# A change to a kernel

A Trainium2 kernel in raw Bass. Each change is traced through the code before it is run; then its result is given, and at the end why.

## The inputs

From the reference program:

~~~python
kernel_name = 'mk_gnn_resnorm_d1_gnn_r8_0c96a6'
_drawn_inputs = setup_inputs
def setup_inputs(seed: int=0):
    np.random.seed(seed)
    _w = jnp.asarray
    def _rec_inputs():
        import jax
        import jax.numpy as jnp
        _gk = jax.random.key(seed)
        x = -0.0006008 + 1.001 * jax.random.normal(jax.random.fold_in(_gk, 1), (6250, 128), jnp.float32)
        src = jax.random.randint(jax.random.fold_in(_gk, 2), (200000,), 0, 6250, jnp.int32)
        dst = jax.random.randint(jax.random.fold_in(_gk, 3), (200000,), 0, 6250, jnp.int32)
        _o = jnp.argsort(dst, stable=True)
        src = src[_o]
        dst = dst[_o]
        edge_type_65 = jax.random.randint(jax.random.fold_in(_gk, 12), (200000,), 0, 65, jnp.int32)
        return (x, src, dst, edge_type_65)
    x, src, dst, edge_type_65 = _rec_inputs()
    def _L0_gnn_setup():
        import jax, jax.numpy as jnp
        import numpy as np
        EPS = 1e-05
        key = jax.random.key(seed)
        ks = jax.random.split(key, 10)
        N, E, F_IN, F_OUT, R = (2500, 80000, 128, 128, 65)
        x = jax.random.normal(ks[0], (N, F_IN), dtype=jnp.float32)
        edge_index = jax.random.randint(ks[1], (2, E), 0, N, dtype=jnp.int64)
        edge_type = jax.random.randint(ks[2], (E,), 0, R, dtype=jnp.int64)
        s = 1.0 / np.sqrt(F_IN)
        W_rel = jax.random.normal(ks[3], (R, F_IN, F_OUT), dtype=jnp.float32) * s
        W_root = jax.random.normal(ks[4], (F_IN, F_OUT), dtype=jnp.float32) * s
        bias = jax.random.normal(ks[5], (F_OUT,), dtype=jnp.float32) * s
        W_res = jax.random.normal(ks[6], (F_IN, F_OUT), dtype=jnp.float32) * s
        b_res = jax.random.normal(ks[7], (F_OUT,), dtype=jnp.float32) * s
        gamma = jnp.ones((F_OUT,), dtype=jnp.float32)
        beta = jnp.zeros((F_OUT,), dtype=jnp.float32)
        return {'x': x, 'edge_index': edge_index, 'edge_type': edge_type, 'W_rel': W_rel, 'W_root': W_root, 'bias': bias, 'W_res': W_res, 'b_res': b_res, 'gamma': gamma, 'beta': beta}
    _L0_gnn_all = _L0_gnn_setup()
    _L0_gnn_in = {k: v for k, v in _L0_gnn_all.items() if k in ('W_rel', 'W_root', 'bias', 'W_res', 'b_res', 'gamma', 'beta')}
    del _L0_gnn_all
    return {'x': x, 'src': src, 'dst': dst, 'edge_type_65': edge_type_65, 'L0_gnn_W_rel': _L0_gnn_in['W_rel'], 'L0_gnn_W_root': _L0_gnn_in['W_root'], 'L0_gnn_bias': _L0_gnn_in['bias'], 'L0_gnn_W_res': _L0_gnn_in['W_res'], 'L0_gnn_b_res': _L0_gnn_in['b_res'], 'L0_gnn_gamma': _L0_gnn_in['gamma'], 'L0_gnn_beta': _L0_gnn_in['beta']}
def setup_inputs(seed=0):
    import zlib
    import numpy as np
    out = dict(_drawn_inputs(seed))
    spreads = {'L0_gnn_gamma': (1.0, 0.2), 'L0_gnn_beta': (0.0, 0.1)}
    factors = {}
    for name, (base, spread) in spreads.items():
        noise = np.random.default_rng([zlib.crc32(name.encode()), seed]).standard_normal(out[name].shape)
        drawn = base * np.exp(spread * noise) if base else spread * noise
        out[name] = jnp.asarray(drawn.astype(out[name].dtype))
    for name, factor in factors.items():
        out[name] = (out[name] * factor).astype(out[name].dtype)
    return out
~~~

## The kernel

This version passes the check below. Parts that the changes do not touch are left out, as marked.

~~~python
from contextlib import ExitStack
import concourse.bass as bass
from concourse import mybir
import numpy as np
F32 = mybir.dt.float32
F32R = mybir.dt.float32r
BF16 = mybir.dt.bfloat16
F16 = mybir.dt.float16
I32 = mybir.dt.int32
ALU = mybir.AluOpType
ACT = mybir.ActivationFunctionType
AX = mybir.AxisListType
ENG = mybir.EngineType
P = 128
GC = 16
TC = 128
SLOTS = 6
WIN = 72
HALO = 64
SB = 16
RING = 18
NOH = 10
NPS = 6
CMAX = 12
PE_CMP = 70
DVE_CMP = 76
DVE_SUM = 94
DVE_W = 96
WARM = 20
DROWS = 3
PE_ROWS = 108
DVE_COLS = 114
PE_OFFS = 116
DVE_OFFS = 122
SCALE = 27720.0
EPS = 1e-5
CLAMPED = "the offsets are clamped to the aggregation region when they are made"
def ceil_div(a, b):
    return -(-a // b)
def gnn(nc, x, src, dst, et, w_rel, w_root, bias, w_res, b_res, gamma, beta, out):
    N, F = x.shape
    E = src.shape[0]
    R = w_rel.shape[0]
    assert F == P and w_rel.shape[1] == P and w_rel.shape[2] == P
    NCH = ceil_div(E, P)
    ELAST = E - (NCH - 1) * P
    G = ceil_div(NCH, GC)
    NPAIR = G // 2
    NTL = ceil_div(NCH, TC)
    NR = NCH - (NTL - 1) * TC
    GT = TC // GC
    GLAST = ceil_div(NR, GC)
    assert G % 2 == 0 and NTL >= 2 and NPAIR >= 3 and 0 < ELAST < P
    W6 = SLOTS * R
    OW = (SLOTS + 1) * R + 1
    GN = WIN + SLOTS
    PREG = 2 * GN * R
    XT = N // P
    NREM = N - XT * P
    assert XT % 4 == 0 and 0 < NREM
    XPIECE = XT // 4
    NROOT = XT // 4 + 1
    IW = OW // 3
    assert OW == 3 * IW
    HB = 2 * IW
    NBLK = ceil_div(N, HB)
    HW = 2 * HALO + P
    EW = HALO + P
    GK = 2048
    NGK = E // GK
    GREM = E - NGK * GK
    assert ELAST == HALO and HALO % SB == 0
    NT = ceil_div(N, P)
    NLAST = N - (NT - 1) * P
    BG = 7
    assert BG - DROWS == 4
    NB = NT // BG
    assert NB * BG == NT and NB > 3
    BNC = 250
    assert N % BNC == 0
    EARLY = N // BNC - 1
    LAST_G = 2 * (NPAIR - 1)
    xtab = nc.dram_tensor("xtab", (N, 2 * F), F32, kind="Internal").ap()
    hinit = nc.dram_tensor("hinit", (P, N), F32, kind="Internal").ap()
    def last_of_group(c):
        return c % GC == GC - 1 or c == NCH - 1
    def pair_len(p):
        return min(2 * GC, NCH - p * 2 * GC)
    def row_loads(t):
        return 8 + 5 * t if t < NTL - 1 else 8 + 5 * (NTL - 2) + 7
    with ExitStack() as ctx:
        def sb(name, shape, dt):
            return ctx.enter_context(nc.sbuf_tensor(name, shape, dt))
        def pb(name, shape, dt):
            return ctx.enter_context(nc.psum_tensor(name, shape, dt))
        def sem(name):
            return ctx.enter_context(nc.semaphore(name))
        wsb = sb("wsb", [P, R * F], F32)
        agg = sb("agg", [P, 2 * PREG], F32)
        H = sb("H", [P, N + WIN], F32)
        xg = [sb(f"xg{s}", [P, 2 * F], F32R) for s in range(RING)]
        onehot = [sb(f"onehot{s}", [P, OW], F32R) for s in range(NOH)]
        srcr = sb("srcr", [P, P], I32)
        dsth = sb("dsth", [P, HW], I32)
        eth = sb("eth", [P, HW], I32)
        prod = sb("prod", [P, HW], F32)
        rel = sb("rel", [P, HW], F16)
        same = sb("same", [P, SB * EW], BF16)
        identb = sb("identb", [P, P], BF16)
        ncnt = sb("ncnt", [P, P], F32)
        vrow = sb("vrow", [P, P], F32)
        rrow = sb("rrow", [P, P], F32)
        segr = sb("segr", [P, P], F32)
        srcf = sb("srcf", [P, P], F32)
        move = sb("move", [P, P], F32)
        carry = sb("carry", [P, P], F32)
        low = sb("low", [P, P], F32)
        wide = sb("wide", [P, P], F32)
        lastm = sb("lastm", [P, P], F32)
        vT = [sb(f"vT{s}", [P, TC], F32) for s in range(2)]
        segT = [sb(f"segT{s}", [P, TC], F32) for s in range(2)]
        srcT = [sb(f"srcT{s}", [P, TC], I32) for s in range(2)]
        offrow = [sb(f"offrow{s}", [1, TC], I32) for s in range(2)]
        brow = sb("brow", [1, NTL * GT], I32)
        lastg = sb("lastg", [P, NTL * GT], F32)
        NFL = 2 * NTL + NTL * GT
        flags = sb("flags", [P, NFL + 1], F32)
        flag = sb("flag", [1, 1], I32)
        tcol = sb("tcol", [P, 12], F32)
        xT = sb("xT", [P, 512], F32)
# ... lines 131 to 140 left out
        iota3 = sb("iota3", [P, 3, IW + 1], F32)
        dpad = sb("dpad", [1, P], I32)
        dend = sb("dend", [P, 1], I32)
        cols = sb("cols", [P, 16], F32)
        bst = sb("bst", [P, N // BNC, 6], F32)
        NS = 3
# ... lines 147 to 151 left out
        XST = (XT + 1) * 2 * F
        pieces = agg[:, 0:XST].rearrange("p (t f) -> p t f", f=2 * F)
        stage = agg[:, 0:XST].bitcast(F32R).rearrange("p (t f) -> p t f", f=2 * F)
        xnat = agg[:, XST:XST + (XT + 1) * F].rearrange("p (t f) -> p t f", f=F)
        assert XST + (XT + 1) * F <= 2 * PREG and XST >= PREG
        rest = agg[:, XST + (XT + 1) * F:2 * PREG]
        xin = agg[:, PREG:PREG + NT * P].rearrange("p (t f) -> p t f", f=F)
        oo = [agg[:, PREG + (NT + s * BG) * P:PREG + (NT + (s + 1) * BG) * P].rearrange("p (t f) -> p t f", f=F)
              for s in range(2)]
        assert (NT + 2 * BG) * P <= PREG
        gdst = agg[:, 0:GK].bitcast(I32)
        get = agg[:, GK:2 * GK].bitcast(I32)
        gkeys = agg[:, 2 * GK:3 * GK]
        gjunk = agg[:, 3 * GK:4 * GK]
        assert 4 * GK <= PREG
        gint = srcr[:, 0:3]
        gcol = tcol
# ... lines 169 to 180 left out
        NCMP = 2 * HALO // SB
        CNT_PAIR = PE_CMP // (2 * GC)
        TURN_PAIR = PE_ROWS // (2 * GC)
        tally = tb[CNT_PAIR % 2]
        turn = tb[TURN_PAIR % 2]
        assert TC % (4 * GC) == 0 and SB % 8 == 0
        assert DVE_CMP > PE_CMP and DVE_CMP % (2 * GC) > 10 and DVE_SUM // (2 * GC) == CNT_PAIR
        assert PE_CMP + 2 * NCMP <= DVE_SUM and DVE_OFFS // (2 * GC) == TURN_PAIR and PE_ROWS % (2 * GC) > 10
        def pair_of_count(t):
            return (t - 1) * TC // (2 * GC) + CNT_PAIR
        def pair_of_turn(t):
            return (t - 1) * TC // (2 * GC) + TURN_PAIR
        rows_in = sem("rows_in")
        x_in = [sem(f"x_in{s}") for s in range(5)]
# ... lines 195 to 199 left out
        hi_rdy = sem("hi_rdy")
        lo_rdy = sem("lo_rdy")
        tab_out = sem("tab_out")
        rows_rdy = sem("rows_rdy")
        identb_rdy = sem("identb_rdy")
        cmp_rdy = sem("cmp_rdy")
        cmp_used = sem("cmp_used")
        count_rdy = sem("count_rdy")
        raw_free = sem("raw_free")
        turn_ps = sem("turn_ps")
        colsT_rdy = sem("colsT_rdy")
        offc_rdy = sem("offc_rdy")
        off_ps = sem("off_ps")
        offs_rdy = sem("offs_rdy")
        oh_rdy = sem("oh_rdy")
        gath = [sem(f"gath{s}") for s in range(RING)]
        agg_ps = sem("agg_ps")
        evac = sem("evac")
        root_tr = sem("root_tr")
        root_xT = sem("root_xT")
        root_ps = sem("root_ps")
        root_h = sem("root_h")
        hinit_out = sem("hinit_out")
        trans_ps = sem("trans_ps")
        h_add = sem("h_add")
        h_tmp = sem("h_tmp")
        bn_step = sem("bn_step")
        dstep = sem("dstep")
        bad_rdy = sem("bad_rdy")
        bad_ps = sem("bad_ps")
        flag_rdy = sem("flag_rdy")
        g_hin = sem("g_hin")
# ... lines 232 to 261 left out
        def rows_ps(b, t):
            return last_banks[2 * (b % NS) + t // 4][:, t % 4 * P:(t % 4 + 1) * P]
        def col(c, n=1):
            return cols[:, c:c + n]
        def tc(c):
            return tcol[:, c:c + 1]
        def colvec(a):
            return a.rearrange("(p a) -> p a", a=1)
        def registers(ap, engine, hi):
            return nc.values_load_multi_w_load_instructions(
                ap, engines=[engine], min_val=0, max_val=hi, skip_runtime_bounds_check_because=CLAMPED)[1]
        def both_paths(eng, fast, general):
            eng.wait_ge(flag_rdy, 1)
            bad = eng.value_load(flag[0:1, 0:1], min_val=0, max_val=P)
            with eng.If(bad == 0):
                fast()
            with eng.Else():
                general()
        def each_chunk(eng, one_chunk):
            with eng.Fori(0, NCH - 1) as i:
                one_chunk(i, P)
            one_chunk(NCH - 1, ELAST)
        GMM = ceil_div(R, 4)
        def agg_group(g):
            base, n = (g // 2 % 2) * PREG, (g % 2) * GN
            return agg[:, base:base + PREG].rearrange("f (r n) -> f n r", r=R)[:, n:n + GN, :]
        @block.sync
        def _(sp):
            def load_rows(t):
                a, n = t * TC * P, TC * P
                def rows(vec, lo, hi):
                    return vec[lo:hi].rearrange("(c e) -> c e", e=P)
                if t == 0:
                    sp.dma_start(dend[:], dst[E - 1:E].rearrange("(a e) -> a e", a=1).to_broadcast([P, 1])).then_inc(rows_in, 16)
                if t < NTL - 1:
                    sp.dma_start(srcr[:], rows(src, a, a + n)).then_inc(rows_in, 16)
                    for tile, vec in ((dsth, dst), (eth, et)):
                        if t == 0:
                            sp.dma_start(tile[0:1, HALO:P], vec[0:HALO].rearrange("(a e) -> a e", a=1)).then_inc(rows_in, 16)
                            sp.dma_start(tile[1:TC, 0:P], rows(vec, HALO, n - HALO)).then_inc(rows_in, 16)
                        else:
                            sp.dma_start(tile[:, 0:P], rows(vec, a - HALO, a - HALO + n)).then_inc(rows_in, 16)
                        sp.dma_start(tile[:, P:HW], rows(vec, a + HALO, a + HALO + n)).then_inc(rows_in, 16)
                    return
                m = NR - 1
                b = a + m * P
                sp.dma_start(srcr[0:m, :], rows(src, a, b)).then_inc(rows_in, 16)
                sp.dma_start(srcr[m:m + 1, 0:ELAST], src[b:E].rearrange("(a e) -> a e", a=1)).then_inc(rows_in, 16)
                for tile, vec in ((dsth, dst), (eth, et)):
                    sp.dma_start(tile[0:NR, 0:P], rows(vec, a - HALO, E)).then_inc(rows_in, 16)
                    sp.dma_start(tile[0:m, P:HW], rows(vec, a + HALO, E)).then_inc(rows_in, 16)
                sp.dma_start(dsth[m:m + 1, P:HW], dpad[0:1, :]).then_inc(rows_in, 16)
            sp.wait_ge(cleared, 3)
            load_rows(0)
            for q in range(4):
                lo, hi = q * XPIECE, (q + 1) * XPIECE
# ... lines 318 to 320 left out
            sp.dma_start(xnat[0:NREM, XT, :], x[XT * P:N, :]).then_inc(x_in[4], 16)
            for q in range(5):
                sp.wait_ge(lo_rdy, q + 1)
                sp.wait_ge(hi_rdy, q + 1)
                if q < 4:
                    lo, hi = q * XPIECE, (q + 1) * XPIECE
                    sp.dma_start(xtab[0:XT * P, :].rearrange("(p t) f -> p t f", t=XT)[:, lo:hi, :],
                                 pieces[:, lo:hi, :]).then_inc(tab_out, 16)
                else:
                    sp.dma_start(xtab[XT * P:N, :], pieces[0:NREM, XT, :]).then_inc(tab_out, 16)
            sp.dma_start(wroot[:], w_root).then_inc(wroot_in, 16)
            sp.dma_start(wres[:], w_res).then_inc(wroot_in, 16)
            for c, a in ((B_BIAS, bias), (B_RES, b_res), (GAM, gamma), (BET, beta)):
                sp.dma_start(col(c), colvec(a)).then_inc(small_in, 16)
            sp.dma_start(wsb[:].rearrange("p (r f) -> p r f", f=F), w_rel.rearrange("r p f -> p r f")).then_inc(w_in, 16)
            for t in range(1, NTL):
                sp.wait_ge(raw_free, t)
                load_rows(t)
                if t == 1:
                    sp.wait_ge(root_h, NROOT)
                    sp.dma_start(hinit, H[:, 0:N]).then_inc(hinit_out, 16)
            def fast():
                pass
            def general():
                sp.wait_ge(hinit_out, 16)
                sp.wait_ge(h_add, 2 * (NPAIR - 2))
                sp.dma_start(H[:, 0:N], hinit).then_inc(g_hin, 16)
                def one_chunk(i, n):
                    sp.wait_ge(g_turn, i + 1)
                    sp.sem_inc(sp_turn)
                    for k, a in enumerate((src, dst, et)):
                        sp.dma_start(gint[0:n, k:k + 1],
                                     a[bass.ds(i * P, n)].rearrange("(p a) -> p a", a=1)).then_inc(g_in, 16)
                    def block(j, m, lo):
                        sp.wait_ge(g_used, i * (NGK + 1) + j + 1)
                        sp.sem_inc(sp_turn)
                        for tile, vec in ((gdst, dst), (get, et)):
                            sp.dma_start(tile[:, 0:m], vec[lo].rearrange("(a e) -> a e", a=1).to_broadcast([P, m])
                                         ).then_inc(g_blk, 16)
                    with sp.Fori(0, NGK) as j:
                        block(j, GK, bass.ds(j * GK, GK))
                    block(NGK, GREM, slice(NGK * GK, E))
                each_chunk(sp, one_chunk)
# ... lines 364 to 367 left out
            both_paths(sp, fast, general)
            def rows(a, b, n):
                return a[b * BG * P:b * BG * P + n * P, :].rearrange("(t p) f -> p t f", p=P)
            for b in range(NB):
                s = b % 2
                sp.wait_ge(o_rdy, b + 1)
                sp.wait_ge(d_rdy, b + 1)
                if b < NB - 1:
                    sp.dma_start(rows(out, b, BG), oo[s]).then_inc(o_out[s], 16)
                else:
                    sp.dma_start(rows(out, b, BG - 1), oo[s][:, 0:BG - 1, :]).then_inc(o_out[s], 16)
                    sp.dma_start(out[(NT - 1) * P:N, :], oo[s][0:NLAST, BG - 1, :]).then_inc(o_out[s], 16)
            sp.wait_ge(o_out[(NB - 1) % 2], 16 * ((NB + 1) // 2 + 1))
            sp.wait_ge(o_out[NB % 2], 16 * (NB // 2))
        @block.gpsimd
        def _(pool):
# ... lines 384 to 387 left out
            nc.gpsimd.memset(ones[:], 1.0).then_inc(consts, 1)
            pool.wait_ge(consts, 1)
            nc.gpsimd.affine_select(out=ident[:], in_=ones[:], compare_op=ALU.is_equal, fill=0.0, base=0,
                                    pattern=[[-1, P]], channel_multiplier=1).then_inc(consts, 1)
            nc.gpsimd.affine_select(out=sel[:].rearrange("p (g k) -> p g k", k=GC),
                                    in_=ones[:].rearrange("p (g k) -> p g k", k=GC), compare_op=ALU.is_equal, fill=0.0,
                                    base=0, pattern=[[-GC, GT], [0, GC]], channel_multiplier=1).then_inc(consts, 1)
            nc.gpsimd.affine_select(out=self_[:], in_=ones[:, 0:GT], compare_op=ALU.is_equal, fill=0.0, base=0,
                                    pattern=[[-GC, GT]], channel_multiplier=1).then_inc(consts, 1)
            for s in range(2):
                nc.gpsimd.affine_select(out=sell[s][:], in_=ones[:, 0:GT], compare_op=ALU.is_equal, fill=0.0,
                                        base=1 - GC, pattern=[[-GC, GT]], channel_multiplier=1).then_inc(consts, 1)
            pool.wait_ge(consts, 6)
            nc.gpsimd.affine_select(out=sell[1][:, GLAST - 1:GLAST], in_=ones[:, 0:1], compare_op=ALU.is_equal,
                                    fill=0.0, base=1 - NR, pattern=[[0, 1]], channel_multiplier=1).then_inc(consts, 1)
            nc.gpsimd.memset(H[:, N:N + WIN], 0.0).then_inc(consts, 1)
            nc.gpsimd.iota(iota3[:], [[IW, 3], [1, IW + 1]], base=0, channel_multiplier=0,
                           allow_small_or_imprecise_dtypes=True).then_inc(consts, 1)
            nc.gpsimd.memset(rest, 0.0).then_inc(consts, 1)
            pool.wait_ge(tab_out, 16 * 5)
            for c in range(NCH):
                t, k = c // TC, c % TC
                if k == 0:
                    pool.wait_ge(colsT_rdy, t + 1)
                if c >= RING:
                    pool.wait_ge(agg_ps, c - RING + 2)
                pool.indirect_dma_start(
                    out=xg[c % RING][:], out_offset=None, in_=xtab.bitcast(F32R),
                    in_offset=bass.IndirectOffsetOnAxis(ap=srcT[t % 2][:, k:k + 1], axis=0)).then_inc(gath[c % RING], 16)
            def fast():
                pass
            def general():
                def one_chunk(i, n):
                    pool.wait_ge(g_in, 48 * (i + 1))
                    pool.sem_inc(pool_turn)
                    pool.indirect_dma_start(
                        out=gx[:], out_offset=None, in_=x,
                        in_offset=bass.IndirectOffsetOnAxis(ap=gint[:, 0:1], axis=0)).then_inc(g_x, 16)
                each_chunk(pool, one_chunk)
            both_paths(pool, fast, general)
        @block.tensor
        def _(pe):
            def sum_matches(t, j):
                q, h = j // 2, j % 2
                pe.wait_ge(cmp_rdy, t * NCMP + j + 1)
                if j == 0 and t == 0:
                    pe.wait_ge(identb_rdy, 1)
                if j == 0 and t >= 1:
                    pe.wait_ge(h_add, 2 * (pair_of_count(t) - 1))
                for g in range(h * SB // 8, (h + 1) * SB // 8):
                    for back in range(2):
                        step = EW - 1 if back else EW
                        at = HALO - 1 - q * SB if back else HALO
                        full = same[:]
                        rows = bass.AP(tensor=full.tensor, offset=full.offset + at + 4 * g * step,
                                       ap=[list(full.ap[0]), [step, 4], [1, P]])
                        ins = nc.tensor.matmul(tally[:].rearrange("p (k e) -> p k e", e=P), identb[:], rows,
                                               start=(j == 0 and g == 0 and back == 0),
                                               stop=(j == NCMP - 1 and g == SB // 4 - 1 and back == 1))
                ins.then_inc(cmp_used, 1)
            def turn_rows(t):
                pe.wait_ge(rows_rdy, t + 1)
                if t >= 1:
                    pe.wait_ge(offs_rdy, t)
                    pe.wait_ge(h_add, 2 * (pair_of_turn(t) - 1))
                nc.tensor.transpose(turn[:, 0:P], vrow[:], ident[:])
                nc.tensor.transpose(turn[:, P:2 * P], segr[:], ident[:])
                nc.tensor.transpose(turn[:, 2 * P:3 * P], srcf[:], ident[:])
                nc.tensor.matmul(turn[:, 3 * P:3 * P + 1], sel[:], tc(T_B), start=True, stop=True).then_inc(turn_ps, 1)
            def turn_offsets(t):
                pe.wait_ge(offc_rdy, t + 1)
                nc.tensor.matmul(turn[0:1, 0:P], tc(T_OFF2), ident[:], start=True, stop=True)
                nc.tensor.matmul(turn[0:1, P:P + GT], tc(T_B), self_[:], start=True, stop=True)
                nc.tensor.matmul(turn[:, 2 * P:2 * P + GT], lastm[:], sell[t == NTL - 1][:], start=True,
                                 stop=True).then_inc(off_ps, 1)
            def root_transpose(b):
                n = 4 if b < NROOT - 1 else 1
                if b == 0:
                    pe.wait_ge(offs_rdy, 1)
                    for q in range(5):
                        pe.wait_ge(x_in[q], 16)
                else:
                    pe.wait_ge(root_xT, b)
                for k in range(n):
                    ins = nc.tensor.transpose(tb[0][:, k * P:(k + 1) * P], xnat[:, 4 * b + k, :], ident[:])
                ins.then_inc(root_tr, 1)
            def root_product(b):
                n = 4 if b < NROOT - 1 else 1
                if b == 0:
                    pe.wait_ge(wroot_in, 32)
                else:
                    pe.wait_ge(root_h, b)
                pe.wait_ge(root_xT, b + 1)
                nc.tensor.matmul(tb[1][:, 0:n * P], wroot[:], xT[:, 0:n * P], start=True, stop=False)
                nc.tensor.matmul(tb[1][:, 0:n * P], wres[:], xT[:, 0:n * P], start=False, stop=True).then_inc(root_ps, 1)
            def aggregate(c):
                s, o = c % RING, c % NOH
                pe.wait_ge(gath[s], 16 * (c // RING + 1))
                pe.wait_ge(oh_rdy, c + 1)
                if c >= NPS:
                    pe.wait_ge(evac, c - NPS + 1)
                w = OW if last_of_group(c) else W6
                carried = c % GC > 0
                for part in range(2):
                    rows = xg[s][:, part * F:(part + 1) * F]
                    ins = nc.tensor.matmul(ps[c % NPS][:, 0:w], rows, onehot[o][:, 0:w], start=(part == 0),
                                           stop=(part == 1 and not carried))
                if carried:
                    s, o = (c - 1) % RING, (c - 1) % NOH
                    for part in range(2):
                        rows = xg[s][:, part * F:(part + 1) * F]
                        ins = nc.tensor.matmul(ps[c % NPS][:, 0:R + 1], rows, onehot[o][:, W6:W6 + R + 1], start=False,
                                               stop=(part == 1))
                ins.then_inc(agg_ps, 1)
            def pair_rhs(p, r):
                a = (p % 2) * PREG
                return agg[:, a:a + PREG].rearrange("f (r g n) -> f r g n", r=R, g=2)[:, r, :, 0:WIN]
            def transform(p, lo, hi):
                if lo == 0:
                    pe.wait_ge(evac, min((p + 1) * 2 * GC, NCH))
                    if p == 0:
                        pe.wait_ge(w_in, 16)
                    if p == 1:
                        pe.wait_ge(root_h, NROOT)
                    if p >= 2:
                        pe.wait_ge(h_add, 2 * (p - 1))
                    for t in range(1, NTL):
                        if p == pair_of_turn(t):
                            pe.wait_ge(offs_rdy, t + 1)
# ... lines 517 to 527 left out
            turn_offsets(0)
            for c in range(NCH):
                p, i, t, k = c // (2 * GC), c % (2 * GC), c // TC, c % TC
                aggregate(c)
                if p >= 1 and i >= 2:
                    n = pair_len(p) - 2
                    lo, hi = R * (i - 2) // n, R * (i - 1) // n
                    if hi > lo:
                        transform(p - 1, lo, hi)
                if p == 0:
                    if i % 2 == 1 and i // 2 < NROOT:
                        root_transpose(i // 2)
                    if i % 2 == 0 and 1 <= i // 2 <= NROOT:
                        root_product(i // 2 - 1)
                if t + 1 < NTL:
                    if PE_CMP <= k < PE_CMP + 2 * NCMP and k % 2 == 0:
                        sum_matches(t + 1, (k - PE_CMP) // 2)
                    if k == PE_ROWS:
# ... lines 546 to 551 left out
            def fast():
                transform(NPAIR - 1, 0, R)
            def general():
                def one_chunk(i, n):
                    pe.wait_ge(g_x, 16 * (i + 1))
                    nc.tensor.transpose(tb[0][:, 0:P], gx[:], ident[:]).then_inc(g_tr, 1)
                    pe.wait_ge(g_xT, i + 1)
                    for q in range(GMM):
                        hi = min(512, R * F - 512 * q)
                        if q >= 1:
                            pe.wait_ge(g_st, i * GMM + q)
                        nc.tensor.matmul(ps[q % 4][:, 0:hi], gxT[:], wsb[:, 512 * q:512 * q + hi], start=True,
                                         stop=True).then_inc(g_mm, 1)
                    for b in range(NBLK):
                        pe.wait_ge(g_oh, i * NBLK + b + 1)
                        nc.tensor.matmul(tb[1][:, 0:HB], gmsg[:], goh[:, 0:HB], start=True,
                                         stop=True).then_inc(g_hp, 1)
                each_chunk(pe, one_chunk)
# ... lines 570 to 572 left out
            for b in range(NB):
# ... lines 574 to 579 left out
                for t in range(BG):
                    i = b * BG + t
                    n = NLAST if i == NT - 1 else P
                    nc.tensor.matmul(rows_ps(b, t)[0:n, :], H[:, i * P:i * P + n], ident[:], start=True, stop=False)
                    nc.tensor.matmul(rows_ps(b, t)[0:n, :], ident[0:n, 0:n], xin[0:n, i, :],
                                     start=False, stop=True).then_inc(sum_ps, 1)
        @block.scalar
        def _(act):
            def evacuate(c, off):
                p, g = c // (2 * GC), c // GC
                n = SLOTS + 1 if last_of_group(c) else SLOTS
                act.wait_ge(agg_ps, c + 1)
                if c % GC:
                    act.wait_ge(evac, c)
                if c % (2 * GC) == 0 and p >= 2:
                    act.wait_ge(trans_ps, p - 1)
                nc.scalar.activation(agg_group(g)[:, bass.ds(off, n), :],
                                     ps[c % NPS][:, 0:n * R].rearrange("f (n r) -> f n r", r=R), ACT.Copy).then_inc(evac, 1)
            def root_copy(b):
                n = 4 if b < NROOT - 1 else 1
                act.wait_ge(root_tr, b + 1)
                if b >= 1:
                    act.wait_ge(root_ps, b)
                nc.scalar.activation(xT[:, 0:n * P], tb[0][:, 0:n * P], ACT.Copy).then_inc(root_xT, 1)
            def split(q):
                lo, hi = (q * XPIECE, (q + 1) * XPIECE) if q < 4 else (XT, XT + 1)
                act.wait_ge(x_in[q], 16)
                nc.scalar.activation(stage[:, lo:hi, 0:F], xnat[:, lo:hi, :], ACT.Copy).then_inc(hi_rdy, 1)
            act.wait_ge(cleared, 3)
            for q in range(5):
                split(q)
            act.wait_ge(consts, 10)
            act.wait_ge(tab_out, 16 * 5)
            offs = ()
            for c in range(NCH):
                t, k = c // TC, c % TC
                if k == 0:
                    act.wait_ge(offs_rdy, t + 1)
                if c % 4 == 0:
                    offs = registers(offrow[t % 2][0:1, k:k + 4], ENG.Activation, WIN - 1)
                if c == 2 * GC:
                    act.wait_ge(root_tr, NROOT)
                evacuate(c, offs[c % 4])
                if c < 2 * GC and c % 2 == 1 and c // 2 < NROOT:
                    root_copy(c // 2)
            def fast():
                pass
            def general():
                def one_chunk(i, n):
                    act.wait_ge(g_tr, i + 1)
                    nc.scalar.activation(gxT[:], tb[0][:, 0:P], ACT.Copy).then_inc(g_xT, 1)
                each_chunk(act, one_chunk)
            both_paths(act, fast, general)
            act.wait_ge(norm_rdy, 1)
            nc.scalar.activation(col(STD), col(STD), ACT.Sqrt).then_inc(std_rdy, 1)
            act.wait_ge(norm_rdy, 2)
            def relu(b):
                h = H[:, b * BG * P:(b + 1) * BG * P]
                nc.scalar.activation(h, h, ACT.Relu, bias=col(SHF), scale=col(SCL)).then_inc(relu_rdy, 1)
            def root_of(b):
                act.wait_ge(lv_rdy, b + 1)
                nc.scalar.activation(lrs[:, b % NS, 1, :], lrs[:, b % NS, 0, :], ACT.Sqrt).then_inc(lstd_rdy, 1)
            def scale_rows(b):
                act.wait_ge(lnorm_rdy, b + 1)
                if b >= 2:
                    act.wait_ge(o_out[b % 2], 16 * (b // 2))
                for t in range(BG - DROWS):
                    n = NLAST if b * BG + t == NT - 1 else P
                    ins = nc.scalar.activation(oo[b % 2][0:n, t, :], rows_ps(b, t)[0:n, :], ACT.Identity,
                                               bias=lrs[0:n, b % NS, 3, t:t + 1], scale=lrs[0:n, b % NS, 2, t:t + 1])
                ins.then_inc(o_rdy, 1)
# ... lines 651 to 660 left out
        def _(dve):
            steps = [0]
            def step(ins):
                ins.then_inc(dstep, 1)
                steps[0] += 1
                return steps[0]
            def split(q):
                lo, hi = (q * XPIECE, (q + 1) * XPIECE) if q < 4 else (XT, XT + 1)
                dve.wait_ge(hi_rdy, q + 1)
                nc.vector.tensor_tensor(stage[:, lo:hi, F:2 * F], xnat[:, lo:hi, :], stage[:, lo:hi, 0:F],
                                        ALU.subtract).then_inc(lo_rdy, 1)
            def rows_of(t):
# ... lines 673 to 685 left out
                rise_at = step(nc.vector.tensor_tensor(tc(T_RISE), tc(T_NEXT), tc(T_B), ALU.subtract))
                return wide_at, prod_at, rise_at
            def segments_of(t, wide_at, prod_at, rise_at):
                last = int(t == NTL - 1)
# ... lines 690 to 697 left out
                nc.vector.scalar_tensor_tensor(out=move[:], in0=eth[:, HALO:EW], scalar=float(W6), in1=segr[:],
                                               op0=ALU.add, op1=ALU.subtract).then_inc(raw_free, 1)
                dve.wait_ge(dstep, rise_at)
                nc.vector.tensor_scalar(flags[:, 2 * t + 1:2 * t + 2], tc(T_RISE), float(SLOTS), None, ALU.is_gt)
                dve.wait_ge(raw_free, t + 1)
                move_at = step(nc.vector.tensor_tensor(move[:], move[:], carry[:], ALU.mult))
                dve.wait_ge(dstep, move_at)
                seg_at = step(nc.vector.tensor_tensor(segr[:], segr[:], move[:], ALU.add))
                return low_at, seg_at
            def shifted(s, n):
                full = rel[:]
                return bass.AP(tensor=full.tensor, offset=full.offset + s, ap=[list(full.ap[0]), [1, n], [1, EW]])
            def compare(t, j):
                h, n = j % 2, SB // 2
                o = same[:, h * n * EW:(h + 1) * n * EW].rearrange("p (k e) -> p k e", e=EW)
                here = rel[:, 0:EW].rearrange("p (a e) -> p a e", a=1).to_broadcast([P, n, EW])
                if t * NCMP + j >= 2:
                    dve.wait_ge(cmp_used, t * NCMP + j - 1)
                nc.vector.tensor_tensor(o, here, shifted(j * n + 1, n), ALU.is_equal).then_inc(cmp_rdy, 1)
            def count(t):
                dve.wait_ge(cmp_used, (t + 1) * NCMP)
                nc.vector.tensor_reduce(ncnt[:], tally[:].rearrange("p (k e) -> p e k", e=P), AX.X,
                                        ALU.add).then_inc(count_rdy, 1)
# ... lines 721 to 733 left out
            def columns_of(t):
                s = t % 2
                dve.wait_ge(turn_ps, t + 1)
                if t >= 2:
                    dve.wait_ge(agg_ps, TC * (t - 1))
                nc.vector.tensor_copy(vT[s][:], turn[:, 0:P])
                nc.vector.tensor_copy(segT[s][:], turn[:, P:2 * P])
                nc.vector.tensor_copy(srcT[s][:], turn[:, 2 * P:3 * P]).then_inc(colsT_rdy, 1)
                at = step(nc.vector.tensor_copy(tc(T_BG), turn[:, 3 * P:3 * P + 1]))
                dve.wait_ge(dstep, at)
# ... lines 744 to 746 left out
                nc.vector.tensor_scalar(tc(T_OFF2), tc(T_OFF), 0.0, float(WIN - 1), ALU.max, ALU.min)
                nc.vector.tensor_scalar(lastm[:], ones[:], tc(T_LASTG), None, ALU.mult).then_inc(offc_rdy, 1)
            def offsets_of(t):
                s, lo, hi = t % 2, t * GT, (t + 1) * GT
                dve.wait_ge(off_ps, t + 1)
                if t >= 2:
                    dve.wait_ge(evac, TC * (t - 1))
                nc.vector.tensor_copy(offrow[s][:], turn[0:1, 0:P])
                nc.vector.tensor_copy(brow[0:1, lo:hi], turn[0:1, P:P + GT])
# ... lines 756 to 760 left out
                nc.vector.tensor_scalar(flags[:, 2 * NTL + lo:2 * NTL + hi], turn[:, 2 * P:2 * P + GT], float(WIN - 1),
                                        None, ALU.is_gt).then_inc(offs_rdy, 1)
            def one_hot(c):
                t, k, o = c // TC, c % TC, c % NOH
                if k == 0:
                    dve.wait_ge(colsT_rdy, t + 1)
                if c >= NOH:
                    dve.wait_ge(agg_ps, c - NOH + 2)
                nc.vector.tensor_scalar(onehot[o][:].rearrange("p (a b) -> p a b", a=3), iota3[:, :, 0:IW], segT[t % 2][:, k:k + 1], vT[t % 2][:, k:k + 1],
                                        ALU.is_equal, ALU.mult).then_inc(oh_rdy, 1)
            def root_add(b):
                dve.wait_ge(root_ps, b + 1)
                if b < NROOT - 1:
                    o = H[:, 0:XT * P].rearrange("o (p t) -> o t p", t=XT)[:, 4 * b:4 * b + 4, :]
                    i = tb[1][:].rearrange("o (t p) -> o t p", p=P)
                else:
                    o, i = H[:, XT * P:N], tb[1][:, 0:NREM]
                nc.vector.tensor_scalar(o, i, col(BSUM), None, ALU.add).then_inc(root_h, 1)
            def add_group(g):
                p, s = g // 2, g % 2
# ... lines 781 to 817 left out
            for c in range(NCH):
# ... lines 819 to 839 left out
                if c == NCH - GC:
                    dve.wait_ge(offs_rdy, NTL)
                    at = step(nc.vector.tensor_reduce(tcol[:, 10:11], flags[:], AX.X, ALU.max))
                    dve.wait_ge(dstep, at)
                    nc.vector.tensor_scalar(col(BAD), tcol[:, 10:11], 0.0, None, ALU.is_gt).then_inc(bad_rdy, 1)
            dve.wait_ge(bad_ps, 1)
            nc.vector.tensor_copy(flag[:], tb[(NPAIR - 1) % 2][0:1, 0:1]).then_inc(flag_rdy, 1)
            def block_stats(lo, hi):
                for c in range(lo, hi):
                    nc.vector.bn_stats(bst[:, c, :], H[:, c * BNC:(c + 1) * BNC]).then_inc(bn_step, 1)
            def fast():
                for g in range(2 * (NPAIR - 2), LAST_G):
                    add_group(g)
                dve.wait_ge(h_add, LAST_G)
                block_stats(0, EARLY)
                for g in range(LAST_G, G):
                    add_group(g)
                dve.wait_ge(h_add, G)
                block_stats(EARLY, N // BNC)
            def general():
                NST = 8
                dve.wait_ge(agg_ps, NCH)
                dve.wait_ge(evac, NCH)
                dve.wait_ge(g_hin, 16)
                nc.vector.tensor_scalar(gblk, iota3[:, 0, 0:NBLK], -float(HB), None, ALU.mult).then_inc(g_used, 1)
                def reset():
                    nc.vector.memset(gint[:, 0:1], 0)
                    nc.vector.memset(gint[:, 1:2], -1000)
                    nc.vector.memset(gint[:, 2:3], 1000).then_inc(g_turn, 1)
                reset()
                def one_chunk(i, n):
                    st = i * NST
                    dve.wait_ge(g_in, 48 * (i + 1))
                    nc.vector.tensor_copy(gcol[:, 0:1], gint[:, 2:3]).then_inc(g_step, 1)
                    nc.vector.tensor_copy(gcol[:, 1:2], gint[:, 1:2]).then_inc(g_step, 1)
                    nc.vector.scalar_tensor_tensor(out=gkey, in0=gint[:, 1:2], scalar=float(R), in1=gint[:, 2:3],
                                                   op0=ALU.mult, op1=ALU.add).then_inc(g_step, 1)
                    dve.wait_ge(g_step, st + 3)
                    nc.vector.tensor_scalar(gdl, gblk, gcol[:, 1:2], None, ALU.add).then_inc(g_step, 1)
                    for j in range(NGK + 1):
                        m = GK if j < NGK else GREM
                        dve.wait_ge(g_blk, 32 * (i * (NGK + 1) + j + 1))
                        nc.vector.scalar_tensor_tensor(out=gkeys[:, 0:m], in0=gdst[:, 0:m], scalar=float(R),
                                                       in1=get[:, 0:m], op0=ALU.mult, op1=ALU.add).then_inc(g_key, 1)
                        dve.wait_ge(g_key, i * (NGK + 1) + j + 1)
                        nc.vector.tensor_scalar(gjunk[:, 0:m], gkeys[:, 0:m], gkey, 0.0, ALU.is_equal, ALU.add,
                                                accum_out=gcnt[:, j:j + 1]).then_inc(g_used, 1)
                        dve.wait_ge(g_used, i * (NGK + 1) + j + 2)
                    nc.vector.tensor_reduce(gcol[:, 2:3], gcnt, AX.X, ALU.add).then_inc(g_step, 1)
                    dve.wait_ge(g_step, st + 5)
                    nc.vector.tensor_scalar(gcol[:, 5:6], gcol[:, 2:3], 1.0, None, ALU.max).then_inc(g_step, 1)
                    dve.wait_ge(g_step, st + 6)
                    nc.vector.reciprocal(gcol[:, 3:4], gcol[:, 5:6]).then_inc(g_step, 1)
                    dve.wait_ge(g_step, st + 7)
                    nc.vector.tensor_scalar(grel, iota3[:, 0, 0:R], gcol[:, 0:1], gcol[:, 3:4], ALU.is_equal,
                                            ALU.mult).then_inc(g_step, 1)
                    dve.wait_ge(g_step, st + 8)
                    dve.wait_ge(g_step, st + 6)
                    adds = R - GMM
                    r = a = 0
                    for q in range(GMM):
                        dve.wait_ge(g_mm, i * GMM + q + 1)
                        m = min(4, R - 4 * q)
                        for k in range(m):
                            part = ps[q % 4][:, k * F:(k + 1) * F]
                            if r == 0:
                                ins = nc.vector.tensor_scalar(gmsg[:], part, grel[:, 0:1], None, ALU.mult)
                            else:
                                if k == 0:
                                    dve.wait_ge(g_st, i * GMM + q)
                                else:
                                    dve.wait_ge(g_msg, i * adds + a)
                                ins = nc.vector.scalar_tensor_tensor(out=gmsg[:], in0=part, scalar=grel[:, r:r + 1],
                                                                     in1=gmsg[:], op0=ALU.mult, op1=ALU.add)
                            r += 1
                            if k == m - 1:
                                ins.then_inc(g_st, 1)
                            else:
                                ins.then_inc(g_msg, 1)
                                a += 1
                    dve.wait_ge(g_st, (i + 1) * GMM)
                    for b in range(NBLK):
                        w = min(HB, N - HB * b)
                        nc.vector.tensor_scalar(goh[:, 0:HB].rearrange("p (a b) -> p a b", a=2), iota3[:, 0:2, 0:IW], gdl[:, b:b + 1], None,
                                                ALU.is_equal).then_inc(g_oh, 1)
                        dve.wait_ge(g_hp, i * NBLK + b + 1)
                        h = H[:, HB * b:HB * b + w]
                        nc.vector.tensor_tensor(h, h, tb[1][:, 0:w], ALU.add).then_inc(g_h, 1)
                    dve.wait_ge(g_h, (i + 1) * NBLK)
                    reset()
                each_chunk(dve, one_chunk)
            def row_stats(b):
# ... lines 932 to 945 left out
                dve.wait_ge(row_step, step[0])
                nc.vector.tensor_scalar(lrs[:, s, 0, :], lmv[:, s, :, 1], EPS, None, ALU.add).then_inc(lv_rdy, 1)
            def row_scales(b):
                s = b % NS
                dve.wait_ge(lstd_rdy, b + 1)
                nc.vector.reciprocal(lrs[:, s, 2, :], lrs[:, s, 1, :]).then_inc(row_step, 1)
                step[0] += 1
                dve.wait_ge(row_step, step[0])
                nc.vector.scalar_tensor_tensor(out=lrs[:, s, 3, :], in0=lmv[:, s, :, 0], scalar=-1.0,
                                               in1=lrs[:, s, 2, :], op0=ALU.mult, op1=ALU.mult).then_inc(lnorm_rdy, 1)
            def scale_last_rows(b):
                dve.wait_ge(lnorm_rdy, b + 1)
                if b >= 2:
                    dve.wait_ge(o_out[b % 2], 16 * (b // 2))
                for t in range(BG - DROWS, BG):
                    n = NLAST if b * BG + t == NT - 1 else P
                    ins = nc.vector.tensor_scalar(oo[b % 2][0:n, t, :], rows_ps(b, t)[0:n, :], lrs[0:n, b % NS, 2, t:t + 1],
                                                  lrs[0:n, b % NS, 3, t:t + 1], ALU.mult, ALU.add)
                ins.then_inc(d_rdy, 1)
            step = [0]
            def tail():
# ... lines 967 to 970 left out
                dve.wait_ge(bn_step, k0 + 1)
                nc.vector.tensor_scalar(col(STD), col(MV + 1), EPS, None, ALU.add).then_inc(norm_rdy, 1)
                dve.wait_ge(std_rdy, 1)
                nc.vector.reciprocal(col(SCL), col(STD)).then_inc(bn_step, 1)
# ... lines 975 to 987 left out
            def fast_and_tail():
                fast()
                tail()
            def general_and_tail():
                general()
                block_stats(0, N // BNC)
                tail()
            both_paths(dve, fast_and_tail, general_and_tail)
_INS = ['x', 'src', 'dst', 'edge_type_65', 'L0_gnn_W_rel', 'L0_gnn_W_root', 'L0_gnn_bias', 'L0_gnn_W_res',
        'L0_gnn_b_res', 'L0_gnn_gamma', 'L0_gnn_beta']
def kernel(**inputs):
# ... lines 999 to 1004 left out
    for name in _INS:
        a = _np.ascontiguousarray(inputs[name])
        arrays[f"in_{name}_dram"] = a
        args.append(nc.dram_tensor(f"in_{name}_dram", a.shape, _mybir.dt.from_np(a.dtype), kind="ExternalInput").ap())
    args.append(nc.dram_tensor("out_0_dram", inputs["x"].shape, _mybir.dt.float32, kind="ExternalOutput").ap())
# ... lines 1010 to 1013 left out
~~~

## The check

Each version is built for the chip and then run in the instruction-level simulator with its race detector on. The run must end, and the outputs must be finite and agree with the reference within bounds. A version can fail by a data race, a semaphore race, a deadlock, NaN or inf, wrong values, a read of memory that it has not written, or a refusal by the build. The simulator fills memory that was never written with NaN and refuses most reads of bytes that still belong to an earlier tile.

## Change 1, to the kernel above

~~~diff
--- before.py
+++ after.py
@@ -21,6 +21,10 @@
 RING = 18
 NOH = 10
 NPS = 6
+SP_MARKS = (28, 70, 112)
+SP_FIRST = 50
+NSX = 3
+XS_AHEAD = 6
 CMAX = 12
 PE_CMP = 70
 DVE_CMP = 76
@@ -34,6 +38,7 @@
 DVE_OFFS = 122
 SCALE = 27720.0
 EPS = 1e-5
+NODES = "the sources are numbers of nodes"
 CLAMPED = "the offsets are clamped to the aggregation region when they are made"
 def ceil_div(a, b):
     return -(-a // b)
@@ -84,6 +89,9 @@
     hinit = nc.dram_tensor("hinit", (P, N), F32, kind="Internal").ap()
     def last_of_group(c):
         return c % GC == GC - 1 or c == NCH - 1
+    by_sp = [c for c in range(SP_FIRST, NCH - 1) if c % TC in SP_MARKS]
+    by_pool = [c for c in range(NCH) if c not in by_sp]
+    turn_of = {c: n for n, c in enumerate(by_pool)} | {c: n for n, c in enumerate(by_sp)}
     def pair_len(p):
         return min(2 * GC, NCH - p * 2 * GC)
     def row_loads(t):
@@ -99,6 +107,9 @@
         agg = sb("agg", [P, 2 * PREG], F32)
         H = sb("H", [P, N + WIN], F32)
         xg = [sb(f"xg{s}", [P, 2 * F], F32R) for s in range(RING)]
+        xf = [sb(f"xf{s}", [P, 2 * F], F32) for s in range(NSX)]
+        xs = sb("xs", [P, 2 * F], F32R)
+        snum = [sb(f"snum{s}", [1, P], I32) for s in range(2)]
         onehot = [sb(f"onehot{s}", [P, OW], F32R) for s in range(NOH)]
         srcr = sb("srcr", [P, P], I32)
         dsth = sb("dsth", [P, HW], I32)
@@ -213,6 +224,9 @@
         offs_rdy = sem("offs_rdy")
         oh_rdy = sem("oh_rdy")
         gath = [sem(f"gath{s}") for s in range(RING)]
+        sgath = [sem(f"sgath{s}") for s in range(NSX)]
+        snum_in = [sem(f"snum_in{s}") for s in range(2)]
+        xs_rdy = sem("xs_rdy")
         agg_ps = sem("agg_ps")
         evac = sem("evac")
         root_tr = sem("root_tr")
@@ -282,6 +296,8 @@
                 one_chunk(i, P)
             one_chunk(NCH - 1, ELAST)
         GMM = ceil_div(R, 4)
+        def rows_in_sbuf(c):
+            return xs if c in by_sp else xg[turn_of[c] % RING]
         def agg_group(g):
             base, n = (g // 2 % 2) * PREG, (g % 2) * GN
             return agg[:, base:base + PREG].rearrange("f (r n) -> f n r", r=R)[:, n:n + GN, :]
@@ -333,12 +349,38 @@
             for c, a in ((B_BIAS, bias), (B_RES, b_res), (GAM, gamma), (BET, beta)):
                 sp.dma_start(col(c), colvec(a)).then_inc(small_in, 16)
             sp.dma_start(wsb[:].rearrange("p (r f) -> p r f", f=F), w_rel.rearrange("r p f -> p r f")).then_inc(w_in, 16)
-            for t in range(1, NTL):
-                sp.wait_ge(raw_free, t)
-                load_rows(t)
-                if t == 1:
+            def numbers(n):
+                c = by_sp[n]
+                sp.dma_start(snum[n % 2][:], src[c * P:(c + 1) * P].rearrange("(a e) -> a e", a=1)
+                             ).then_inc(snum_in[n % 2], 16)
+            def gather_rows(n):
+                s = n % NSX
+                if n >= NSX:
+                    sp.wait_ge(xs_rdy, n - NSX + 1)
+                sp.wait_ge(snum_in[n % 2], 16 * (n // 2 + 1))
+                for q in range(0, P, 4):
+                    nodes = nc.values_load_multi_w_load_instructions(
+                        snum[n % 2][0:1, q:q + 4], engines=[ENG.SP], min_val=0, max_val=N - 1,
+                        skip_runtime_bounds_check_because=NODES)[1]
+                    for i in range(4):
+                        sp.dma_start(xf[s][q + i:q + i + 1, :], xtab[bass.ds(nodes[i], 1), :]
+                                     ).then_inc(sgath[s], 16)
+            sp.wait_ge(raw_free, 1)
+            load_rows(1)
+            numbers(0)
+            loaded = 1
+            for n, c in enumerate(by_sp):
+                if n + 1 < len(by_sp):
+                    numbers(n + 1)
+                gather_rows(n)
+                if n == 0:
                     sp.wait_ge(root_h, NROOT)
                     sp.dma_start(hinit, H[:, 0:N]).then_inc(hinit_out, 16)
+                if c // TC == loaded and loaded + 1 < NTL:
+                    loaded += 1
+                    sp.wait_ge(raw_free, loaded)
+                    load_rows(loaded)
+            assert loaded == NTL - 1
             def fast():
                 pass
             def general():
@@ -405,15 +447,15 @@
                            allow_small_or_imprecise_dtypes=True).then_inc(consts, 1)
             nc.gpsimd.memset(rest, 0.0).then_inc(consts, 1)
             pool.wait_ge(tab_out, 16 * 5)
-            for c in range(NCH):
+            for n, c in enumerate(by_pool):
                 t, k = c // TC, c % TC
                 if k == 0:
                     pool.wait_ge(colsT_rdy, t + 1)
-                if c >= RING:
-                    pool.wait_ge(agg_ps, c - RING + 2)
+                if n >= RING:
+                    pool.wait_ge(agg_ps, by_pool[n - RING] + 2)
                 pool.indirect_dma_start(
-                    out=xg[c % RING][:], out_offset=None, in_=xtab.bitcast(F32R),
-                    in_offset=bass.IndirectOffsetOnAxis(ap=srcT[t % 2][:, k:k + 1], axis=0)).then_inc(gath[c % RING], 16)
+                    out=xg[n % RING][:], out_offset=None, in_=xtab.bitcast(F32R),
+                    in_offset=bass.IndirectOffsetOnAxis(ap=srcT[t % 2][:, k:k + 1], axis=0)).then_inc(gath[n % RING], 16)
             def fast():
                 pass
             def general():
@@ -481,21 +523,24 @@
                 nc.tensor.matmul(tb[1][:, 0:n * P], wroot[:], xT[:, 0:n * P], start=True, stop=False)
                 nc.tensor.matmul(tb[1][:, 0:n * P], wres[:], xT[:, 0:n * P], start=False, stop=True).then_inc(root_ps, 1)
             def aggregate(c):
-                s, o = c % RING, c % NOH
-                pe.wait_ge(gath[s], 16 * (c // RING + 1))
+                n, o = turn_of[c], c % NOH
+                if c in by_sp:
+                    pe.wait_ge(xs_rdy, n + 1)
+                else:
+                    pe.wait_ge(gath[n % RING], 16 * (n // RING + 1))
                 pe.wait_ge(oh_rdy, c + 1)
                 if c >= NPS:
                     pe.wait_ge(evac, c - NPS + 1)
                 w = OW if last_of_group(c) else W6
                 carried = c % GC > 0
                 for part in range(2):
-                    rows = xg[s][:, part * F:(part + 1) * F]
+                    rows = rows_in_sbuf(c)[:, part * F:(part + 1) * F]
                     ins = nc.tensor.matmul(ps[c % NPS][:, 0:w], rows, onehot[o][:, 0:w], start=(part == 0),
                                            stop=(part == 1 and not carried))
                 if carried:
-                    s, o = (c - 1) % RING, (c - 1) % NOH
+                    o = (c - 1) % NOH
                     for part in range(2):
-                        rows = xg[s][:, part * F:(part + 1) * F]
+                        rows = rows_in_sbuf(c - 1)[:, part * F:(part + 1) * F]
                         ins = nc.tensor.matmul(ps[c % NPS][:, 0:R + 1], rows, onehot[o][:, W6:W6 + R + 1], start=False,
                                                stop=(part == 1))
                 ins.then_inc(agg_ps, 1)
@@ -595,6 +640,11 @@
                     act.wait_ge(trans_ps, p - 1)
                 nc.scalar.activation(agg_group(g)[:, bass.ds(off, n), :],
                                      ps[c % NPS][:, 0:n * R].rearrange("f (n r) -> f n r", r=R), ACT.Copy).then_inc(evac, 1)
+            def round_rows(n):
+                act.wait_ge(sgath[n % NSX], 16 * P * (n // NSX + 1))
+                if n >= 1:
+                    act.wait_ge(agg_ps, by_sp[n - 1] + 2)
+                nc.scalar.activation(xs[:], xf[n % NSX][:], ACT.Copy).then_inc(xs_rdy, 1)
             def root_copy(b):
                 n = 4 if b < NROOT - 1 else 1
                 act.wait_ge(root_tr, b + 1)
@@ -620,6 +670,8 @@
                 if c == 2 * GC:
                     act.wait_ge(root_tr, NROOT)
                 evacuate(c, offs[c % 4])
+                if c + XS_AHEAD in by_sp:
+                    round_rows(turn_of[c + XS_AHEAD])
                 if c < 2 * GC and c % 2 == 1 and c // 2 < NROOT:
                     root_copy(c // 2)
             def fast():
~~~

### Trace

1. The diff, in order.
   - Constants: `SP_MARKS`, `SP_FIRST = 50`, `NSX = 3`, `XS_AHEAD = 6`, `NODES`.
   - Lists `by_sp`, `by_pool` and map `turn_of` split the chunks.
   - New SBUF: `xf` (3 x [P, 256] F32), `xs` ([P, 256] F32R), `snum` (2 x [1, P] I32).
   - New semaphores: `sgath` x3, `snum_in` x2, `xs_rdy`.
   - `rows_in_sbuf(c)` selects `xs` or an `xg` slot.
   - SP: `numbers`, `gather_rows` (128 one-row reads of `xtab` per chunk), and a new order of `load_rows` and the `hinit` store.
   - Pool: ring index and wait now go by `by_pool`.
   - PE: `aggregate` waits on `xs_rdy` or `gath`.
   - ACT: `round_rows` copies `xf` to `xs`, 6 chunks ahead.

2. The numbers. E = 200000 gives NCH = 1563 and NTL = 13, with NR = 27 in the last tile. Tile 0 gives chunks 70 and 112 (28 is below 50). Tiles 1 to 11 give three each: 156, 198, 240, and so on. In tile 12 the first mark would be 1564, past the end. So `by_sp` has 35 entries and `by_pool` 1528. No mark is k = 0, so Pool still meets every `if k == 0` wait on `colsT_rdy`.

3. Space. Growth is 3*1024 + 1024 + 2*512 = 5120 bytes a partition. Printed allocations before the change:
   - `wsb` 33280, `agg` 81120, `H` 25288, `xg` 18432, `onehot` 18240: 176360.
   - `srcr` 512, `dsth`/`eth`/`prod` 3072, `rel` 512, `same` 6144, `identb` 256: 186856.
   - Ten [P, P] F32 tiles 5120, `vT`/`segT`/`srcT` 3072, `offrow` 1024, `brow` and `lastg` 832, `flags` 524: 197428.
   - `flag` and `tcol` 52, `xT` 2048, `iota3` 1836, `dpad` and `dend` 516, `cols` 64, `bst` 600: 202544.

   With the growth this is 207664, against about 212992 usable. Allocations in lines 131 to 140 and 147 to 151 are left out, so the total cannot be formed. The printed part fits.

4. Pool ring. At n = 18, `by_pool[0] + 2` = 2, so `aggregate(1)`, the last reader of chunk 0, is done. Chunk 71 is n = 70, slot 16, and waits for `by_pool[52] + 2` = 54; `aggregate(52)` and `aggregate(53)` are the readers of that slot's old rows. PE waits `16 * (n // RING + 1)` with the same n, so the counts agree. The waits always name an earlier chunk.

5. `xs` is one buffer. Could `round_rows(n)` overwrite rows still in use? Chunk 70 is read by `aggregate(70)` and, as carried rows, by `aggregate(71)`, since 71 % 16 > 0. `round_rows(1)` waits `agg_ps` at 72, reached on completion of `aggregate(71)`. The marks mod 16 are 12, 6 and 0; chunk 112 starts a group and is still carried into 113. Closed by `by_sp[n - 1] + 2`.

6. `xf` reuse. `gather_rows(3)` writes slot 0 after `xs_rdy >= 1`, the completion of the ACT copy out of slot 0. `sgath[s]` gains 128 * 16 = 2048 per trip and ACT waits 2048 * (n // 3 + 1), the full count. The last trip, n = 34, waits 2048 * 12 on slot 1. The next round's increments come only after `xs_rdy`, which follows this wait. No other increment can meet it.

7. `snum`. `numbers(2)` overwrites `snum[0]` after the register loads of `gather_rows(0)` on the same sequencer, whose values the preceding DMAs already consumed. `snum_in[0]` reaches 32 only with the second load. The index bytes come from `src`, an input, in the same edge order as `srcT`.

8. Deadlock. SP at n = 2 (chunk 156) waits only on `snum_in`, then on `raw_free` 2, produced by DVE during tile 0. At n = 5 (chunk 284) it waits `xs_rdy` 3, given after `evacuate(150)`. ACT there needs `agg_ps` 114, already met. The store of `hinit` follows `gather_rows(0)` and waits `root_h` 13, which comes from pair 0 and needs no SP chunk. `loaded` goes from 1 to 12 over tiles 1 to 11, so the assertion holds. No cycle appears in the printed lines.

9. Operands. ACT reads F32 `xf` and writes F32R `xs`, both in SBUF. `xtab` holds values already rounded by `stage`, so a second rounding should leave them unchanged. The DMA is F32 to F32 on SP, with no cast.

10. Who orders the bytes of `xtab` before SP reads them? They are written by SP's own five stores, `sp.dma_start(xtab[...], pieces[...]).then_inc(tab_out, 16)`. Pool protects its reads with `pool.wait_ge(tab_out, 16 * 5)`. SP's route to its first read, `sp.dma_start(xf[s][q + i:q + i + 1, :], xtab[bass.ds(nodes[i], 1), :])`, is `raw_free` 1, `load_rows(1)`, `numbers(0)`, `numbers(1)`, `snum_in[0]` 16, then the reads. No `tab_out` wait stands there.

11. Does program order on SP suffice? The Trainium skill, on DMA engines, says two DMAs on the same queue are not ordered: a later one may read before an earlier write has landed, and the author must wait on the completion semaphore. The kernel's own `general` obeys this with `sp.wait_ge(hinit_out, 16)` before reading back `hinit`.

12. Does another wait carry `tab_out` indirectly? `raw_free` 1 comes from DVE in `segments_of(0)`, fed by row loads. `lo_rdy` and `hi_rdy` precede the stores, so they prove nothing about completion. The `root_h` wait would help: Pool's first gather follows `tab_out`, and root work is interleaved with `aggregate(0)`. It stands after `gather_rows(n)` for n = 0, too late for the first 128 reads. `xs_rdy` binds only from n = 3. ACT's `tab_out` wait does precede `round_rows`, yet orders the copy, not the DMA reads. Parts of `rows_of`, `segments_of` and the preludes are left out; the printed DVE lines show no use of `xtab` that would call for such a wait.

13. Weighing. Ring, `xs`, `xf`, counts and progress all close. What stays open is the first SP gather reading DRAM `xtab` with nothing printed ordering it after the table stores. In time the stores may well have landed, so values could come out right, but the accesses are unordered. The forecast is a data race on `xtab`, with some doubt left by the hidden DVE prelude and by how same-queue DMAs are judged.

Verdict before the run: it fails with a data race (chance of passing: 35 in 100).

### Result

The version failed with a data race.

~~~text
RaceCondition: Single-core race (core 0)
READ(xtab) without proper synchronization with prior op WRITE(xtab) that updates tab_out to 48, but this READ only waited on tab_out >= 0. Both are SDMA packets (numbered per (queue, engine) ring, over the whole run, in the order their producers registered them): prior is packets on HWDGE queue of SP (qSPDynamicHW) engines 0,1,2,3,4,5,6,7,8,9,10,11,12,13,14,15 (#15 on engine 0); current is packets on HWDGE queue of SP (qSPDynamicHW) engines 0 (#32 on engine 0): the two DMAs spray these bytes over their engines differently (or the simulator does not know which engine moves which byte of one of  [cut]
Prior Instruction I-75 :  SP DMACopy wait:S[hi_rdy]>=3 out=[dt.float32@xtab_set+6144:[[12288, 128], [1, 3072]]] in=[dt.float32@agg_set+6144:[[20280, 128], [1, 3072]]] queue=qSPDynamicHW mode=Copy oob_is_err=True cce_op=AluOpType.bypass single_packet=False ant_dge_precooked=True  update:S[tab_out]+=16
Current Instruction I-111 :  SP DMACopy out=[dt.float32@xf0_set:[[256, 1], [1, 256]], R64[SP_bcreg0_lo:SP_bcreg0_hi]] in=[dt.float32@xtab_set:R[SP_tmp_109][[256, 1], [1, 256]], R64[SP_bcreg0_lo:SP_bcreg0_hi]] queue=qSPDynamicHW mode=Copy oob_is_err=True cce_op=AluOpType.bypass single_packet=False ant_dge_precooked=True  update:S[sgath0]+=16
~~~

## Trying a fix

Steps 10 to 12 found it. Prior I-75 is SP's third table store, with `hi_rdy` 3 and `tab_out` 48; current I-111 is a one-row read into `xf0`, with `tab_out` 0 waited. All five stores need `tab_out` 80 before `gather_rows(0)`.

~~~diff
--- before.py
+++ after.py
@@ -369,4 +369,5 @@
             load_rows(1)
             numbers(0)
+            sp.wait_ge(tab_out, 16 * 5)
             loaded = 1
             for n, c in enumerate(by_sp):
~~~

The wait follows `numbers(0)` and precedes every SP read of `xtab`, so all five stores have landed first. They were issued earlier on SP and need nothing later from it, so the wait adds no cycle. No space or count changes. The ring, `xs`, `xf` and `snum` waits close by recount, including 2048 increments per `sgath` trip. The remaining risk is a second fault that the early race hid, in left-out lines or in the 35 new gathers. Chance of passing: 86 in 100.

The patched version passed the check.

The run confirms that the wait for 80 on `tab_out` closes the race, and the check finds no second fault in the 35 gathers; the patched version was not run on a chip. It cures the fault: all five stores have landed before SP's first read. Beyond the reads it holds back only work that follows on SP, first `numbers(1)`; `load_rows(1)` and `numbers(0)` stay ahead. The change stays whole, and no other printed place needs mending.

## Why change 1 failed

The deciding rule comes from the Trainium skill's page on DMA: a DMA's read is not ordered after an earlier DMA's write even on one engine and queue, and it must be issued after a wait for the writer's full completion count.

Before the change the table was read only from Pool, behind `pool.wait_ge(tab_out, 16 * 5)`. A chip could gather stale rows without such a wait on SP. With the load of `numbers(0)` in between, the stores have likely landed by then (not run).

The trace in hindsight. The forecast before the change was run was right, and by the right cause. Steps 10 to 12 decided it and hold, the search for an indirect carrier included. Recounted: 35 and 1528 chunks, 207664 bytes for the printed tiles, 2048 per `sgath` trip with 12 trips on slot 1, where the last trip falls, and 114 for `agg_ps`. The result settles the doubt in step 13 over how same-queue DMAs are judged: these, spread differently over engines, are reported. The patched version also passes with the ring, `xs`, `xf` and space of steps 3 to 8 unchanged. Part of steps 8 and 12 leaned on left-out lines for when `raw_free` rises.

To carry over. When a change lets a second queue read a DRAM table, check that its first read comes after a wait for the full completion count of the stores, made on this queue or carried to it by another wait, even if the same queue issued them.
